# A change to a kernel

A Trainium2 kernel in raw Bass. Each change is traced through the code before it is run; then its result is given, and at the end why.

## The inputs

From the reference program:

~~~python
kernel_name = 'mk_decoder_postln_d2_seqx_r8_7b1a79'
~~~

The reference program's inputs, by name, type and shape:

~~~text
x: float32 [32, 128, 128]
ctx_1024: float32 [32, 77, 128]
fside_Bx16xSxS2_0: float32 [32, 16, 128, 77]
fside_SxS2_0: float32 [128, 77]
mask_BxS2_bf0: bool [32, 77]
L0_attn_wq: float32 [128, 128]
L0_attn_wk: float32 [128, 128]
L0_attn_wv: float32 [128, 128]
L0_attn_wo: float32 [128, 128]
L0_xattn_Wq1: float32 [8, 128, 16]
L0_xattn_Wk1: float32 [8, 128, 16]
L0_xattn_Wv1: float32 [8, 128, 16]
L0_xattn_Wo1: float32 [128, 128]
L0_xattn_Wq2: float32 [8, 128, 16]
L0_xattn_Wk2: float32 [8, 128, 16]
L0_xattn_Wv2: float32 [8, 128, 16]
L0_xattn_Wo2: float32 [128, 128]
L0_xattn_E1: float32 [64, 128]
L0_xattn_D1: float32 [128, 64]
L0_xattn_E2: float32 [64, 128]
L0_xattn_D2: float32 [128, 64]
L0_xattn_g1: float32 [128]
L0_xattn_b1: float32 [128]
L0_xattn_g2: float32 [128]
L0_xattn_b2: float32 [128]
L0_xattn_g3: float32 [128]
L0_xattn_b3: float32 [128]
L0_ffn_router_w: float32 [8, 128]
L0_ffn_router_bias: float32 [8]
L0_ffn_sw1: float32 [128, 256]
L0_ffn_sw3: float32 [128, 256]
L0_ffn_sw2: float32 [256, 128]
L0_ffn_ew1: float32 [8, 128, 128]
L0_ffn_ew2: float32 [8, 128, 128]
L1_attn_ln_w: float32 [128]
L1_attn_ln_b: float32 [128]
L1_attn_W_in: float32 [128, 512]
L1_attn_conv_w: float32 [256, 1, 4]
L1_attn_conv_b: float32 [256]
L1_attn_W_xproj: float32 [256, 40]
L1_attn_W_dt: float32 [8, 256]
L1_attn_b_dt: float32 [256]
L1_attn_A_log: float32 [256, 16]
L1_attn_D_param: float32 [256]
L1_attn_W_out: float32 [256, 128]
L1_xattn_Wq: float32 [128, 128]
L1_xattn_bq: float32 [128]
L1_xattn_Wk: float32 [128, 128]
L1_xattn_bk: float32 [128]
L1_xattn_Wv: float32 [128, 128]
L1_xattn_bv: float32 [128]
L1_xattn_Wo: float32 [128, 128]
L1_xattn_bo: float32 [128]
L1_ffn_gate_W: float32 [8, 128]
L1_ffn_W_gate: float32 [8, 512, 128]
L1_ffn_W_up: float32 [8, 512, 128]
L1_ffn_W_down: float32 [8, 128, 512]
~~~

## The kernel

This version passes the check below. Parts that the changes do not touch are left out, as marked.

~~~python
from contextlib import ExitStack
import concourse.bass as bass
import numpy as np
from concourse import mybir
F32 = mybir.dt.float32
BF16 = mybir.dt.bfloat16
ALU = mybir.AluOpType
ACT = mybir.ActivationFunctionType
AX_X = mybir.AxisListType.X
P = 128
B = 32
D = 128
GB = 4
NG = B // GB
# ... lines 15 to 19 left out
class Core:
# ... lines 21 to 26 left out
    def sems(self, prefix, names):
        made = {n: self.nc.alloc_semaphore(name=prefix + n) for n in names.split()}
        self.phase += made.values()
# ... lines 30 to 35 left out
def group(c, g):
    return c.X[:, bass.ds(g * GB, GB), :]
# ... lines 38 to 64 left out
def pipeline(eng, slot, shift, n, setup, early, prepare, step, end):
    def body(g, par, left):
        for i in range(shift, n):
            step(g, par, i, left)
            for name, stage in prepare.items():
                if left and slot[name] == i:
                    stage(g + 1, 1 - par)
            for name, stage in early.items():
                if left == 2 and slot[name] == i:
                    stage(g + 2, par)
        for i in range(shift):
            if left:
                step(g + 1, 1 - par, i, left)
            for name, stage in end.items():
                if slot[name] == i:
                    stage(g, par)
    setup()
    for stages, g in ((early, 0), (prepare, 0), (early, 1)):
        for stage in stages.values():
# ... lines 84 to 86 left out
    with eng.Fori(0, NG // 2 - 1) as k:
# ... lines 88 to 91 left out
def attention(c, tag, cross, W, wsem, wcount, xsem=None, loads=None):
# ... lines 93 to 96 left out
    UN = 2 * GB
    VB = HG * (32 + DH)
    SCALE = DH ** -0.5
    s = c.sems(tag, "xs xTp xT kp rot q k bd vp v z s_ready mx ma d e sm rr ex rTp ptp pt o_ready oT yp yr y2 xw cs cTp cT am rc amg " + LN_SEMS)
# ... lines 101 to 119 left out
    Y = sb("Y", [P, GB, D])
# ... lines 121 to 130 left out
    def bank(i, rows=P, n=512):
        return PS[0:rows, i, 0:n]
# ... lines 133 to 136 left out
    def schedule(eng, prelude, body):
        prelude()
        with eng.Fori(0, NG // 2 - 1) as i:
# ... lines 140 to 143 left out
    with nc.Block() as block:
        @block.sync
        def _(sp):
            if loads is not None:
                loads(sp)
            if cross:
                sp.dma_start(Cs[:, :, :], c.dram["ctx"][:, 0:GB, :]).then_inc(s["cs"], 16)
                with sp.Fori(1, NG) as g:
# ... lines 152 to 154 left out
        def _(pool):
            def rows(g):
                nc.gpsimd.tensor_copy(Xs[:, :, :], group(c, g)).then_inc(s["xs"], 1)
            def keys(g, par):
                if cross:
                    nc.gpsimd.tensor_tensor(am[:, par], padr[:, bass.ds(g * GB, GB), :], am8[:, :].rearrange("p (o k) -> p o k", o=1).to_broadcast([P, GB, S2]), ALU.add).then_inc(s["amg"], 1)
                    pool.wait_ge(s["k"], g + 1)
                else:
                    pool.wait_ge(s["rot"], g * 4 + 2)
                    nc.gpsimd.tensor_tensor(flat(kT[:, :, :]), R[:, 0, :], R[:, 1, :], ALU.add).then_inc(s["k"], 1)
                    pool.wait_ge(s["k"], g + 1)
                for j in range(HG):
                    nc.gpsimd.tensor_tensor(flat(BD[:, par, j]), flat(kT[:, :, :]), W["hmask"][:, j:j + 1].to_broadcast([D, GB * KL]), ALU.mult).then_inc(s["bd"], 1)
                if not cross:
                    pool.wait_ge(s["rot"], g * 4 + 4)
                    nc.gpsimd.tensor_tensor(QM[:, par, :], R[:, 2, :], R[:, 3, :], ALU.add).then_inc(s["q"], 1)
            def prelude():
# ... lines 172 to 176 left out
                rows(0)
                pool.wait_ge(wsem, wcount)
# ... lines 179 to 183 left out
                keys(0, 0)
# ... lines 185 to 187 left out
                rows(1)
            def body(g, par, left):
                if left:
                    if left == 2:
                        pool.wait_ge(s["xTp"], g + 2)
                        rows(g + 2)
                    keys(g + 1, 1 - par)
                if cross:
                    nc.gpsimd.tensor_tensor(XB[:, :, :], group(c, g), W["bo"][:, :].rearrange("p (o d) -> p o d", o=1).to_broadcast([P, GB, D]), ALU.add).then_inc(s["y2"], 1)
# ... lines 197 to 202 left out
        def _(act):
            def exps(g, u):
                act.wait_ge(s["d"], g * UN + u + 1)
                nc.scalar.activation(E[:, u % 2], DD[:, u % 2], ACT.Exp, scale=SCALE).then_inc(s["e"], 1)
# ... lines 207 to 209 left out
            def values(g, par):
                act.wait_ge(s["vp"], g + 1)
                nc.scalar.copy(V[:, par].rearrange("p m (j c) -> p m j c", c=32 + DH)[:, :, :, 0:DH], bank(AUX).rearrange("p (m j d) -> p m j d", j=HG, d=DH)).then_inc(s["v"], 1)
            def context(g):
                act.wait_ge(s["cTp"], g + 1)
                nc.scalar.copy(flat(cT[:, :, :]), bank(AUX, D, GB * S2)).then_inc(s["cT"], 1)
            def keys(g):
                act.wait_ge(s["kp"], g * 2 + 1)
                act.wait_ge(s["bd"], g * HG)
                nc.scalar.activation(flat(kT[:, :, :]), bank(AUX, D, GB * S2), ACT.Identity, bias=W["bk"][:, 0:1]).then_inc(s["k"], 1)
            def queries(g, par):
                act.wait_ge(s["kp"], g * 2 + 2)
                for gp in range(4):
                    ins = nc.scalar.activation(QM[:, par, gp, :], bank(AUX), ACT.Identity, scale=W["gmask"][:, gp:gp + 1], bias=bqm[:, gp:gp + 1])
                ins.then_inc(s["q"], 1)
# ... lines 225 to 227 left out
            def slot(g, u, left):
# ... lines 229 to 231 left out
                if u + 1 < UN or left:
                    act.wait_ge(s["sm"], g * UN + u)
                    exps(g + (u + 1) // UN, (u + 1) % UN)
            def prelude():
                act.wait_ge(wsem, wcount)
# ... lines 237 to 239 left out
                if cross:
                    context(0)
                    act.wait_ge(s["am"], 3)
                    first_keys()
                    queries(0, 0)
                else:
                    values(0, 0)
                exps(0, 0)
                act.wait_ge(s["ptp"], 1)
                nc.scalar.copy(PT[:, 0], PS[0:KL, 4:6, :].rearrange("p i (h q) -> p (i h) q", q=P)).then_inc(s["pt"], 1)
                exps(0, 1)
                x_transposed(1)
            def body(g, par, left):
                for u in range(1, UN):
                    slot(g, u, left)
                    if left:
                        if cross:
                            if u == 1:
                                context(g + 1)
                            if u == 2:
                                keys(g + 1)
                            if u == 3:
                                queries(g + 1, 1 - par)
                        elif u == 6:
                            values(g + 1, 1 - par)
# ... lines 265 to 272 left out
        def _(dve):
            def less_max(g, par, u):
                hf, b = u % 2, u // 2
                at = g * UN + u + 1
# ... lines 277 to 279 left out
                dve.wait_ge(s["s_ready"], at)
                if not (isinstance(g, int) and g == 0 and u < 2):
                    dve.wait_ge(s["e"], at - 2)
                if cross:
# ... lines 284 to 287 left out
                    dve.wait_ge(s["ma"], at)
                    nc.vector.tensor_reduce(m, d, AX_X, ALU.max).then_inc(s["mx"], 1)
                    dve.wait_ge(s["mx"], at)
                    nc.vector.tensor_tensor(d, d, mb, ALU.subtract).then_inc(s["d"], 1)
                else:
                    nc.vector.tensor_reduce(m, units(hf), AX_X, ALU.max).then_inc(s["mx"], 1)
                    dve.wait_ge(s["mx"], at)
                    nc.vector.tensor_tensor(d, units(hf), mb, ALU.subtract).then_inc(s["d"], 1)
            def sums(g, u):
                dve.wait_ge(s["e"], g * UN + u + 1)
                nc.vector.tensor_reduce(sm[:, u * HU:(u + 1) * HU], E[:, u % 2], AX_X, ALU.add).then_inc(s["sm"], 1)
# ... lines 299 to 303 left out
            def values(g, par):
                dve.wait_ge(s["vp"], g + 1)
                for b in range(GB):
                    ins = nc.vector.tensor_tensor(V[:, par, 4 * b:4 * b + 4].rearrange("p m (j c) -> p m j c", c=32 + DH)[:, :, :, 0:DH],
                                                  PS[0:KL, AUX, b * D:(b + 1) * D].rearrange("p (m j d) -> p m j d", j=HG, d=DH),
                                                  W["bv"][0:KL, :].rearrange("p (m j d) -> p m j d", j=HG, d=DH), ALU.add)
                ins.then_inc(s["v"], 1)
            def prelude():
                dve.wait_ge(wsem, wcount)
# ... lines 313 to 316 left out
                if cross:
                    values(0, 0)
# ... lines 319 to 321 left out
                less_max(0, 0, 0)
                less_max(0, 0, 1)
                sums(0, 0)
                less_max(0, 0, 2)
                sums(0, 1)
                if not cross:
                    rotate(1, 0)
            def body(g, par, left):
                for u in range(2, UN):
                    if u + 1 < UN:
                        less_max(g, par, u + 1)
                        sums(g, u)
                    else:
                        sums(g, u)
                        dve.wait_ge(s["sm"], g * UN + UN)
                        nc.vector.reciprocal(rr[:, :], sm[:, :]).then_inc(s["rr"], 1)
                        if left:
                            less_max(g + 1, 1 - par, 0)
                    if left:
                        if cross:
                            if u == 4:
                                values(g + 1, 1 - par)
# ... lines 344 to 348 left out
                if left:
                    less_max(g + 1, 1 - par, 1)
                    dve.wait_ge(s["rr"], g + 1)
                    sums(g + 1, 0)
                dve.wait_ge(s["yp"], g + 1)
                if cross:
                    dve.wait_ge(s["y2"], g + 1)
                nc.vector.tensor_tensor(flat(Y[:, :, :]), bank(AUX), flat(XB[:, :, :] if cross else group(c, g)), ALU.add).then_inc(s["yr"], 1)
                dve.wait_ge(s["yr"], g + 1)
                ln_stats(dve, nc, Y, ln, s, g + 1)
                if left:
                    less_max(g + 1, 1 - par, 2)
                    sums(g + 1, 1)
                    if left == 2 and not cross:
                        rotate(g + 2, 0)
                ln_apply(dve, nc, group(c, g), Y, ln, s, g + 1, s["xw"])
            schedule(dve, prelude, body)
        @block.tensor
        def _(pe):
# ... lines 368 to 422 left out
            def outputs(g, par, u):
                hf, b = u % 2, u // 2
                pe.wait_ge(s["pt"], g * UN + u + 1)
                if u == 0:
                    pe.wait_ge(s["v"], g + 1)
                for h in [i % 2 * HG + i // 2 for i in range(HU)]:
                    gp, j = 2 * hf + h // HG, h % HG
                    ins = nc.tensor.matmul(PS[32 * gp:32 * gp + 32, OUT, b * P:(b + 1) * P], V[:, par, b * 4 + gp, 32 * j:32 * j + 32], PT[:, u % 2, h, :],
                                           start=(j == 0), stop=(j == HG - 1))
                ins.then_inc(s["o_ready"], 1)
            def prelude():
                pe.wait_ge(wsem, wcount)
# ... lines 435 to 444 left out
                outputs(0, 0, 0)
                transpose_x(1)
            def body(g, par, left):
                for u in range(1, UN):
# ... lines 449 to 473 left out
                    outputs(g, par, u)
# ... lines 475 to 482 left out
                if left:
                    outputs(g + 1, 1 - par, 0)
# ... lines 485 to 490 left out
def linear_attention_block(c, W, wsem, wcount, out):
# ... lines 492 to 496 left out
    LANES = 2
    NI = NG // LANES
# ... lines 499 to 503 left out
    class Lane:
        def __init__(self, i):
            sb = lambda n, sh, dt=F32: c.sb(f"x{i}_" + n, sh, dt, ctx)
            self.i = i
            self.s = c.sems(f"x{i}_", "ys cs cTp cT yTp yT q kv vs mx d e sm rc pk pq a bda sTp sT bm tt o y2 n b "
                            "d1 hs d2 x " + LN_SEMS)
            self.Y = sb("Y", [P, GB, D])
            self.Y2 = sb("Y2", [P, GB, D])
            self.YT = sb("YT", [D, T])
            self.Cs = sb("Cs", [S2, GB, D])
            self.cT = sb("cT", [D, GB, S2])
            self.DD = sb("DD", [P, 2, GB, D])
            self.E = sb("E", [P, 2, GB, D])
            self.mx = sb("mx", [P, 2, GB * H])
            self.sm = sb("sm", [P, 2, GB * H])
            self.V = sb("V", [P, GB, D])
            self.BDA = sb("BDA", [D, GB, D])
            self.sT = sb("sT", [D, T])
            self.TT = sb("TT", [P, 2, GB * 4, W16])
            self.hs = sb("hs", [HID, T])
            self.ln = {k: (v if k in ("half", "eps") else sb("ln_" + k, v.shape)) for k, v in c.ln.items()}
        def bank(self, k, r=P):
            return PS[0:r, 4 * self.i + k, :]
        def part(self, k, r, b, n=D):
            return PS[r, 4 * self.i + k, b * n:(b + 1) * n]
# ... lines 529 to 540 stand in the diff
            for L in lanes:
                sp.dma_start(L.Cs[:, :, :], c.dram["ctx"][:, L.i * GB:(L.i + 1) * GB, :]).then_inc(L.s["cs"], 16)
            with sp.Fori(1, NI) as g:
                for L in lanes:
                    sp.wait_ge(L.s["cTp"], g)
                    sp.dma_start(L.Cs[:, :, :], c.dram["ctx"][:, bass.ds((g * LANES + L.i) * GB, GB), :]).then_inc(L.s["cs"], 16)
        @block.gpsimd
        def _(pool):
            def keys(k):
                def stage(L, g):
                    K = KL[k]
                    pool.wait_ge(L.s["rc"], g * 2 + k)
                    nc.gpsimd.tensor_tensor(heads(L.DD[0:K, 1]), heads(L.E[0:K, 1]), each(L.sm[0:K, 1, :], K), ALU.mult).then_inc(L.s["pk"], 1)
                return stage
            def rstd(k):
                def stage(L, g):
                    ln_rstd(pool, nc, L.ln, L.s, g * 4 + k)
                return stage
            def setup():
# ... lines 560 to 576 stand in the diff
                act.wait_ge(wsem, wcount)
                act.wait_ge(wp, 2)
                nc.scalar.copy(M[:, :, :], PS[:, 0, 0:2 * D].rearrange("p (i d) -> p i d", i=2)).then_inc(ws, 1)
            def context(L, g):
                act.wait_ge(L.s["cTp"], g + 1)
                nc.scalar.copy(flat(L.cT[:, :, :]), L.bank(2)[:, 0:GB * S2]).then_inc(L.s["cT"], 1)
            def y_transposed(k):
                def stage(L, g):
                    act.wait_ge(L.s["yTp"], g * 3 + k)
                    if k < 3:
                        nc.scalar.copy(L.YT[:, :].rearrange("p (b w a) -> p b w a", b=GB, w=W8), L.bank(3).rearrange("p (b a w) -> p b w a", b=GB, w=W8)).then_inc(L.s["yT"], 1)
                    else:
                        nc.scalar.copy(L.YT[:, :], L.bank(3)).then_inc(L.s["yT"], 1)
                return stage
            def values(k):
                def stage(L, g):
                    act.wait_ge(L.s["kv"], g * 2 + k)
                    nc.scalar.copy(flat(L.V[0:KL[k], :, :]), L.bank(2, KL[k])).then_inc(L.s["vs"], 1)
                return stage
            def exps(k, i):
                def stage(L, g):
                    n = P if i == 0 else KL[k]
                    act.wait_ge(L.s["d"], g * 4 + (2 * k + i - 1))
                    nc.scalar.activation(flat(L.E[0:n, i]), flat(L.DD[0:n, i]), ACT.Exp, scale=DH ** -0.25).then_inc(L.s["e"], 1)
                return stage
            def softmax_transposed(k):
                def stage(L, g):
                    act.wait_ge(L.s["sTp"], g * 2 + k)
                    nc.scalar.copy(L.sT[:, :], L.bank(3)).then_inc(L.s["sT"], 1)
                return stage
# ... lines 607 to 614 stand in the diff
                def stage(L, g):
                    n = P if i == 0 else KL[k]
                    at = g * 4 + (2 * k + i - 1)
                    src = L.bank(i, n).rearrange("p (m d) -> p m d", d=DH)
                    dve.wait_ge(L.s["q" if i == 0 else "kv"], g * 2 + k)
                    nc.vector.tensor_reduce(L.mx[0:n, i, :], src, AX_X, ALU.max).then_inc(L.s["mx"], 1)
                    dve.wait_ge(L.s["mx"], at)
                    nc.vector.tensor_tensor(heads(L.DD[0:n, i]), src, each(L.mx[0:n, i, :], n), ALU.subtract).then_inc(L.s["d"], 1)
                return stage
            def sums(k):
                def stage(L, g):
                    K = KL[k]
                    for i, n in ((0, P), (1, K)):
                        dve.wait_ge(L.s["e"], g * 4 + (2 * k + i - 1))
                        nc.vector.tensor_reduce(L.mx[0:n, i, :], heads(L.E[0:n, i]), AX_X, ALU.add).then_inc(L.s["sm"], 1)
                    dve.wait_ge(L.s["sm"], g * 4 + 2 * k)
                    if K < P:
                        nc.vector.reciprocal(L.sm[:, 0, :], L.mx[:, 0, :])
                    nc.vector.reciprocal(L.sm[0:K, 1, :] if K < P else L.sm[:, :, :], L.mx[0:K, 1, :] if K < P else L.mx[:, :, :]).then_inc(L.s["rc"], 1)
                    dve.wait_ge(L.s["rc"], g * 2 + k)
                    nc.vector.tensor_tensor(heads(L.DD[:, 0]), heads(L.E[:, 0]), each(L.sm[:, 0, :], P), ALU.mult).then_inc(L.s["pq"], 1)
                return stage
            def diagonal(k):
                def stage(L, g):
                    dve.wait_ge(L.s["a"], g * 2 + k)
                    nc.vector.tensor_tensor(L.BDA[:, :, :], bd(L.bank(2)), row(W["bdm"][:, :]), ALU.mult).then_inc(L.s["bda"], 1)
                return stage
            def reshape(k):
                def stage(L, g):
                    dve.wait_ge(L.s["bm"], g * 2 + k)
                    nc.vector.transpose(L.TT[:, :, :, :].rearrange("p w m a -> p m w a"), L.bank(0).rearrange("p (m w a) -> p m w a", w=2, a=W16)).then_inc(L.s["tt"], 1)
                return stage
            def residual(k, done, bk):
                def stage(L, g):
                    dve.wait_ge(L.s[done], g * (1 if k == 3 else 2) + (1 if k == 3 else k))
                    nc.vector.tensor_tensor(flat(L.Y2[:, :, :]), L.bank(bk), flat(L.Y[:, :, :]), ALU.add).then_inc(L.s["y2"], 1)
                    dve.wait_ge(L.s["y2"], g * 4 + k)
                    ln_stats(dve, nc, L.Y2, L.ln, L.s, g * 4 + k)
                return stage
            def post_norm(k):
                def stage(L, g):
                    dve.wait_ge(L.s["mv"], g * 4 + k)
                    for b in range(GB):
                        ins = nc.vector.scalar_tensor_tensor(L.Y2[:, b, :], L.Y2[:, b, :], L.ln["mv"][:, b, 0:1], W[f"g{k}"][:, :], ALU.subtract, ALU.mult)
                    ins.then_inc(L.s["n"], 1)
                    dve.wait_ge(L.s["n"], g * 3 + k)
                    dve.wait_ge(L.s["rs"], g * 4 + k)
                    for b in range(GB):
                        ins = nc.vector.scalar_tensor_tensor(L.Y[:, b, :], L.Y2[:, b, :], L.ln["rs"][:, b:b + 1], W[f"b{k}"][:, :], ALU.mult, ALU.add)
                    ins.then_inc(L.s["b"], 1)
                return stage
            def outer_sum(L, g):
                dve.wait_ge(L.s["b"], g * 3 + 3)
                nc.vector.tensor_tensor(L.Y2[:, :, :], L.Y[:, :, :], group(c, g * LANES + L.i), ALU.add).then_inc(L.s["y2"], 1)
                dve.wait_ge(L.s["y2"], g * 4 + 4)
# ... lines 670 to 677 stand in the diff
                for b in range(GB):
                    ins = nc.tensor.transpose(L.part(k, slice(0, P), b, rows), src[0:rows, b, :], c.identf[0:rows, 0:rows])
                ins.then_inc(L.s[done], 1)
            def context(L, g):
                pe.wait_ge(L.s["cs"], g * 16 + 16)
                transposes(L, 2, L.Cs, "cTp", S2)
            def y_transposed(k):
                def stage(L, g):
                    if k == 1:
                        pe.wait_ge(L.s["ys"], g + 1)
                    else:
                        pe.wait_ge(L.s["b"], g * 3 + (k - 1))
                    transposes(L, 3, L.Y, "yTp")
                return stage
            def queries(k):
                def stage(L, g):
                    pe.wait_ge(L.s["yT"], g * 3 + k)
                    for b in range(GB):
                        q = L.part(0, slice(0, P), b)
                        ins = nc.tensor.matmul(q, L.YT[:, b * P:(b + 1) * P], W[f"wq{k}"][:, :], start=True, stop=k == 2)
                        if k == 1:
                            ins = nc.tensor.matmul(q, c.identb[:, :], W["qmask"][:, :], start=False, stop=True)
                    ins.then_inc(L.s["q"], 1)
                return stage
            def keys_values(k):
                def stage(L, g):
                    pe.wait_ge(L.s["cT"], g + 1)
                    for i in (0, 1):
                        for b in range(GB):
                            src = L.YT[:, b * P:(b + 1) * P] if k == 1 else L.cT[:, b, :]
                            ins = nc.tensor.matmul(L.part(1 + i, slice(0, KL[k]), b), src, W[f"wkv{k}"][:, i, :], start=True, stop=True)
                    ins.then_inc(L.s["kv"], 1)
                return stage
            def softmax_transposed(k):
                def stage(L, g):
                    pe.wait_ge(L.s["pq"], g * 2 + k)
                    transposes(L, 3, L.DD[:, 0], "sTp")
                return stage
            def products(k):
                def stage(L, g):
                    K = KL[k]
                    pe.wait_ge(L.s["pk"], g * 2 + k)
                    pe.wait_ge(L.s["vs"], g * 2 + k)
                    for b in range(GB):
                        ins = nc.tensor.matmul(L.part(2, slice(0, P), b), L.DD[0:K, 1, b, :], L.V[0:K, b, :], start=True, stop=True)
                    ins.then_inc(L.s["a"], 1)
                return stage
            def outputs(k):
                def stage(L, g):
                    pe.wait_ge(L.s["sT"], g * 2 + k)
                    pe.wait_ge(L.s["bda"], g * 2 + k)
                    for b in range(GB):
                        ins = nc.tensor.matmul(L.part(0, slice(0, P), b), L.sT[:, b * P:(b + 1) * P], L.BDA[:, b, :], start=True, stop=True)
                    ins.then_inc(L.s["bm"], 1)
                return stage
            def projection(k):
                def stage(L, g):
                    pe.wait_ge(L.s["tt"], g * 2 + k)
                    for b in range(GB):
                        for hl in (0, 1):
                            for w in (0, 1):
                                rows = L.TT[:, w, 4 * b:4 * b + 4, :].rearrange("p f a -> p (f a)")
                                ins = nc.tensor.matmul(L.part(1, slice(64 * hl, 64 * hl + 64), b), rows, W[f"wo{k}"][:, hl, w, :],
                                                       start=(w == 0), stop=(w == 1))
                    ins.then_inc(L.s["o"], 1)
                return stage
            def setup():
                pe.wait_ge(wsem, wcount)
                for i in (1, 2):
                    nc.tensor.matmul(PS[:, 0, (i - 1) * D:i * D], W[f"e{i}"][:, :], W[f"d{i}"][:, :], start=True, stop=True).then_inc(wp, 1)
                pe.wait_ge(ws, 1)
            def hidden(L, g):
                pe.wait_ge(L.s["yT"], g * 3 + 3)
                nc.tensor.matmul(L.bank(1), M[:, 0, :], L.YT[:, :], start=True, stop=True).then_inc(L.s["d1"], 1)
            def mlp_output(L, g):
                pe.wait_ge(L.s["hs"], g + 1)
# ... lines 754 to 761 stand in the diff
    n = sel.shape[1]
    idx = t["idx"][:, :].rearrange("p (o e) -> p o e", o=1).to_broadcast([P, n, 8])
    bc = lambda ap: ap.rearrange("p (n o) -> p n o", o=1).to_broadcast([P, n, 8])
    at = 0
    def step(ins):
        nonlocal at
        at += 1
        ins.then_inc(s["t"], 1)
        dve.wait_ge(s["t"], base + at)
    for src, oh in ((sel, t["oh1"]), (t["sel2"][:, :, :], t["oh2"])):
        step(nc.vector.tensor_reduce(t["m"][:, :], src, AX_X, ALU.max))
        step(nc.vector.tensor_tensor(t["key"][:, :, :], src, bc(t["m"][:, :]), ALU.is_equal))
        step(nc.vector.tensor_tensor(t["key"][:, :, :], t["key"][:, :, :], idx, ALU.mult))
        step(nc.vector.tensor_reduce(t["m"][:, :], t["key"][:, :, :], AX_X, ALU.max))
        step(nc.vector.tensor_tensor(oh[:, :, :], t["key"][:, :, :], bc(t["m"][:, :]), ALU.is_equal))
        if oh is t["oh1"]:
            step(nc.vector.scalar_tensor_tensor(t["sel2"][:, :, :], oh[:, :, :], -BIG, src, ALU.mult, ALU.add))
TOP2 = 11
def routed_ffn(c, W, wsem, wcount, out):
    nc, X, PS = c.nc, c.X, c.PS
    NE, SC = 8, 2
    SH = 2
    SLOT = {"stats": 0, "rstd": 0, "norm": 1, "gate": 2, "other": 2, "product": 2, "activate": 3, "route1": 3, "route2": 5, "route3": 6, "route4": 6,
            "shared": 6, "start": 7, "x_T": 5, "x_copy": 7, "rows": 6}
# ... lines 786 to 796 left out
    for n in ("key", "sel2", "oh1", "oh2", "ss"):
# ... lines 798 to 806 left out
    def first(g, e):
        return isinstance(g, int) and g == 0 and e < 2
    with nc.Block() as block:
        @block.gpsimd
        def _(pool):
            def rows(g, par):
                if not isinstance(g, int) or g > 0:
                    pool.wait_ge(s["xTp"], g)
                nc.gpsimd.tensor_copy(Xs[:, :, :], group(c, g)).then_inc(s["xs"], 1)
            def rstd(g, par):
                ln_rstd(pool, nc, ln, s, g + 1)
            pipeline(pool, SLOT, SH, NE, lambda: None, {"rows": rows}, {}, lambda g, par, e, left: None, {"rstd": rstd})
        @block.scalar
        def _(act):
# ... lines 821 to 828 left out
            def step(g, par, e, left):
                act.wait_ge(s["ep"], g * NE + e + 1)
                if not first(g, e):
                    act.wait_ge(s["ey"], g * NE + e - 1)
                nc.scalar.activation(G[:, e % 2, :], bank(6 + e % 2), ACT.Gelu).then_inc(s["ge"], 1)
            pipeline(act, SLOT, SH, NE, lambda: act.wait_ge(wsem, wcount), {"x_copy": x_copy}, {"activate": activate}, step, {})
        @block.vector
        def _(dve):
            def route(part):
                def stage(g, par):
                    base = {1: 0, 2: 3, 3: 3 + TOP2, 4: 3 + TOP2 + 6}[part]
                    k = base
# ... lines 841 to 852 left out
                    if part == 3:
                        step(nc.vector.tensor_tensor(t["key"][:, :, :], t["oh1"][:, :, :], t["oh2"][:, :, :], ALU.add))
                        step(nc.vector.tensor_tensor(t["ss"][:, :, :], t["key"][:, :, :], sc[:, :, :], ALU.mult))
# ... lines 856 to 859 left out
                    if part == 4:
# ... lines 861 to 863 left out
                        step(nc.vector.tensor_tensor(t["key"][:, :, :], t["key"][:, :, :], bc(den[:, 3, :]), ALU.mult))
                        step(nc.vector.tensor_tensor(comb[:, par], t["ss"][:, :, :], t["key"][:, :, :], ALU.add))
# ... lines 866 to 871 left out
            def start(g, par):
                dve.wait_ge(s["y0"], g + 1)
                nc.vector.tensor_tensor(flat(Acc[:, par]), bank(2), flat(group(c, g)), ALU.add).then_inc(s["acc0"], 1)
# ... lines 875 to 883 left out
            def norm(g, par):
                ln_apply(dve, nc, group(c, g), Acc[:, par], ln, s, g + 1, s["x"])
            pipeline(dve, SLOT, SH, NE, lambda: dve.wait_ge(wsem, wcount), {},
# ... lines 887 to 889 left out
        def _(pe):
# ... lines 891 to 918 left out
            def hidden(g, par, e):
                if not first(g, e):
                    pe.wait_ge(s["ge"], g * NE + e - 1)
                nc.tensor.matmul(bank(6 + e % 2), W["ew1"][:, e, :], xT[:, par, :], start=True, stop=True).then_inc(s["ep"], 1)
            def step(g, par, e, left):
                if isinstance(g, int) and g == 0 and e == 0:
                    hidden(0, 0, 0)
                    hidden(0, 0, 1)
                pe.wait_ge(s["ge"], g * NE + e + 1)
                if not first(g, e):
# ... lines 929 to 932 left out
                if e + 2 < NE:
                    hidden(g, par, e + 2)
                elif left:
                    hidden(g + 1, 1 - par, e + 2 - NE)
            pipeline(pe, SLOT, SH, NE, lambda: pe.wait_ge(wsem, wcount), {"x_T": transpose}, {"gate": gate, "other": other, "shared": shared}, step, {})
    c.end_phase(ctx)
PHASES[3] = routed_ffn
def state_space(c, W, wsem, wcount, out):
    nc, X, PS = c.nc, c.X, c.PS
    CH, NS, DC = 2, 16, 4
    NI = NS * CH
    ND = 4
    SH = 8
    s = c.sems("m_", "A cw wc xp0 z0 nm n xnp xnT xpc z zc sz u dtp dtr bcp hi r sp dv ab e w l t m dt du "
                     "B C dA dBu h Cs hC yacc y1 y2 yp r2 x " + LN_SEMS + " ist imv ilv irs")
# ... lines 948 to 960 left out
    L = sb("L", [P, CH, T])
# ... lines 962 to 970 left out
    ln, iln = c.ln, {k: (c.sb("m_i" + k, v.shape, F32, ctx) if k not in ("half", "eps") else v) for k, v in c.ln.items()}
# ... lines 972 to 974 left out
    SLOT = {"gated": 3, "output": 0, "residual": 5, "rstd": 4, "norm": 7, "project_z": 8, "z_copy": 14, "project_x": 10, "silus": 17, "dt_b_c": 15,
            "parts": 21, "rest": 19, "middle": 20, "last": 20, "dt": 18, "dt_bias": 24, "one_more": 23, "logs": 26,
            "rounding": 23, "softplus": 25, "inputs": 26, "inner_stats": 11, "inner_rstd": 12, "inner_norm": 18, "xn_T": 23, "xn_copy": 28}
    def first(g, i, depth):
        return isinstance(g, int) and g == 0 and i < depth
    with nc.Block() as block:
        @block.sync
        def _(sp):
            sp.dma_start(Wc[:, :, :], c.dram["w4_cwr"]).then_inc(s["cw"], 16)
        @block.gpsimd
        def _(pool):
            def setup():
                nc.gpsimd.memset(nm[:, 2, :], -1.0)
                nc.gpsimd.memset(xnT[:, :, 0:DC - 1], 0.0).then_inc(s["xp0"], 1)
                nc.gpsimd.memset(dA[:, :, :, 0:1], 0.0).then_inc(s["z0"], 1)
                pool.wait_ge(wsem, wcount)
                pool.wait_ge(s["xp0"], 1)
                pool.wait_ge(s["cw"], 16)
                nc.gpsimd.tensor_tensor(Wc[:, :, :], Wc[:, :, :], W["win"][:, 0:CH * P].rearrange("p (o e) -> p o e", o=1).to_broadcast([D, DC, CH * P]), ALU.mult).then_inc(s["wc"], 1)
# ... lines 994 to 1004 left out
            def step(g, par, i, left):
                n = i // CH
                pool.wait_ge(s["h"], g * NI + i + 1)
                pool.wait_ge(s["Cs"], g * NS + n + 1)
                if not first(g, i, ND):
                    pool.wait_ge(s["yacc"], g * NI + i - ND + 1)
# ... lines 1011 to 1013 left out
            pipeline(pool, SLOT, SH, NI, setup, {"inner_rstd": inner_norm}, {"inputs": inputs}, step, {"rstd": norm})
        @block.scalar
        def _(act):
            def setup():
                act.wait_ge(wsem, wcount)
                act.wait_ge(s["xp0"], 1)
                act.wait_ge(s["z0"], 1)
                nc.scalar.activation(A[:, :, :], W["alog"][:, :, :], ACT.Exp).then_inc(s["A"], 1)
                act.wait_ge(s["A"], 1)
                nc.scalar.activation(A[:, :, :], A[:, :, :], ACT.Copy, scale=-1.0).then_inc(s["A"], 1)
                act.wait_ge(s["A"], 2)
# ... lines 1025 to 1059 left out
            def step(g, par, i, left):
# ... lines 1061 to 1063 left out
                if not first(g, i, ND):
                    act.wait_ge(s["h"], g * NI + i - ND + 1)
                nc.scalar.activation(dA[:, i % ND, :, 1:P], bl(DT[:, par, ch, :])[:, :, 1:P], ACT.Exp, scale=A[:, ch, n:n + 1]).then_inc(s["dA"], 1)
                if ch == 1:
                    act.wait_ge(s["C"], g * NS + n + 1)
                    if not first(g, n, ND):
                        act.wait_ge(s["hC"], g * NI + CH * (n - ND + 1))
                    nc.scalar.copy(Cs[:, n % ND, :], bank(3)).then_inc(s["Cs"], 1)
            pipeline(act, SLOT, SH, NI, setup, {"inner_norm": inner_norm, "xn_copy": normalised}, {"z_copy": z_copied, "silus": silus, "parts": parts, "dt_bias": step_sizes, "logs": logs}, step, {})
        @block.vector
        def _(dve):
            def setup():
                dve.wait_ge(wsem, wcount)
                dve.wait_ge(s["xp0"], 1)
                dve.wait_ge(s["z0"], 1)
            def stats(g, par):
                ln_stats(dve, nc, group(c, g), iln, si, g + 1)
# ... lines 1081 to 1087 left out
            def last(g, par):
# ... lines 1089 to 1104 left out
            def step(g, par, i, left):
# ... lines 1106 to 1108 left out
                if ch == 0:
                    dve.wait_ge(s["B"], g * NS + n + 1)
                    if not first(g, n, 1):
                        dve.wait_ge(s["h"], g * NI + i - 1)
                u = 4 if ch == 0 else 1 + n % 2
                nc.vector.tensor_tensor(bank(u), bank(1 + n % 2), DU[:, par, ch, :], ALU.mult).then_inc(s["dBu"], 1)
                dve.wait_ge(s["dBu"], g * NI + i + 1)
                dve.wait_ge(s["dA"], g * NI + i + 1)
                if not first(g, i, ND):
                    dve.wait_ge(s["hC"], g * NI + i - ND + 1)
                nc.vector.tensor_tensor_scan(hst[:, i % ND, :], dA[:, i % ND].rearrange("p b l -> p (b l)"), bank(u), 0.0, ALU.mult, ALU.add).then_inc(s["h"], 1)
            def gated(g, par):
                dve.wait_ge(s["yacc"], g * NI + NI)
# ... lines 1122 to 1124 left out
                nc.vector.tensor_tensor(YG[:, :, :], YG[:, :, :], SZ[:, par], ALU.mult).then_inc(s["y2"], 1)
            def residual(g, par):
                dve.wait_ge(s["yp"], g + 1)
                nc.vector.scalar_tensor_tensor(flat(Xn[:, :, :]), flat(group(c, g)), 2.0, bank(7), ALU.mult, ALU.add).then_inc(s["r2"], 1)
                dve.wait_ge(s["r2"], g + 1)
                ln_stats(dve, nc, Xn, ln, s, g + 1)
            def norm(g, par):
                ln_apply(dve, nc, group(c, g), Xn, ln, s, g + 1, s["x"])
            pipeline(dve, SLOT, SH, NI, setup, {"inner_stats": stats},
                     {"rest": rest, "middle": middle, "last": last, "one_more": one_more, "rounding": rounding, "softplus": softplus}, step,
                     {"gated": gated, "residual": residual, "norm": norm})
        @block.tensor
        def _(pe):
            def setup():
                pe.wait_ge(wsem, wcount)
                pe.wait_ge(s["wc"], 1)
# ... lines 1141 to 1171 left out
            def spread_b(g, par, n):
                if n == 0:
                    pe.wait_ge(s["sp"], g * 3 + 3)
                if not first(g, n, 2):
                    pe.wait_ge(s["h"], g * NI + CH * (n - 1))
                nc.tensor.matmul(bank(1 + n % 2), W["sel"][:, n:n + 1].to_broadcast([96, P]), hi[:, par, :], start=True, stop=True).then_inc(s["B"], 1)
            def spread_c(g, par, n):
                if n == 0:
                    pe.wait_ge(s["sp"], g * 3 + 3)
                if not first(g, n, 1):
                    pe.wait_ge(s["Cs"], g * NS + n)
                nc.tensor.matmul(bank(3), W["sel"][:, NS + n:NS + n + 1].to_broadcast([96, P]), hi[:, par, :], start=True, stop=True).then_inc(s["C"], 1)
            def step(g, par, i, left):
# ... lines 1185 to 1200 left out
                pe.wait_ge(s["hC"], g * NI + i + 1)
                nc.tensor.matmul(bank(5 + ch), c.identf[:, :], hC[:, i % ND, :], start=(n == 0), stop=(n == NS - 1)).then_inc(s["yacc"], 1)
            def output(g, par):
                pe.wait_ge(s["y2"], g + 1)
# ... lines 1205 to 1208 left out
            pipeline(pe, SLOT, SH, NI, setup, {"xn_T": transposed}, {"project_z": project_z, "project_x": project_x, "dt_b_c": dt_b_c, "dt": step_sizes}, step,
# ... lines 1210 to 1212 left out
def context_attention(c, W, wsem, wcount, out):
    attention(c, "k_", True, W, wsem, wcount)
PHASES[5] = context_attention
def sinkhorn_ffn(c, W, wsem, wcount, out):
    nc, X, PS = c.nc, c.X, c.PS
    NE, F, ITERS, SK_EPS = 8, 512, 20, 0.05
# ... lines 1219 to 1221 left out
    RB = 4
# ... lines 1223 to 1231 left out
    gs = list(c.sems("e_", " ".join(f"g{i}" for i in range(RB))).values())
    ys = list(c.sems("e_", " ".join(f"y{i}" for i in range(RB))).values())
    yl = list(c.sems("e_", " ".join(f"l{i}" for i in range(RB))).values())
# ... lines 1235 to 1243 left out
    for n, (sh, dt) in late_weights().items():
        W[n] = sb("w_" + n, sh, dt)
    for n in ("key", "sel2", "oh1", "oh2"):
# ... lines 1247 to 1270 left out
    rows = lambda ap: ap.rearrange("p (b o) -> p b o", o=1).to_broadcast([P, B, NE])
# ... lines 1272 to 1277 left out
    with nc.Block() as block:
        @block.sync
        def _(sp):
# ... lines 1281 to 1283 left out
            for n in late_weights():
                full = tuple(slice(None) for _ in W[n].shape)
                sp.dma_start(W[n][full], c.dram[f"w6_{n}"]).then_inc(s["we" if n in ("wg", "wu", "wd") else "wl"], 16)
            for i in range(NT - RB, NT):
                sp.wait_ge(ys[i % RB], landed(i))
# ... lines 1289 to 1296 left out
            for g in range(NG):
# ... lines 1298 to 1300 left out
                sp.dma_start(out[g * GB:(g + 1) * GB, :, :].rearrange("b p d -> p b d"), group(c, g)).then_inc(s["out"], 16)
            sp.wait_ge(s["out"], 16 * NG)
        @block.gpsimd
        def _(pool):
# ... lines 1305 to 1309 left out
            def scatter(i):
                pool.wait_ge(s["yc"], i + 1)
                nc.gpsimd.indirect_dma_start(out=YD[:, :], out_offset=bass.IndirectOffsetOnAxis(ap=ids[:, i:i + 1], axis=0),
                                             in_=Yo[:, i % RB, :], in_offset=None).then_inc(ys[i % RB], 16)
# ... lines 1314 to 1324 left out
        def _(act):
            act.wait_ge(wsem, wcount)
# ... lines 1327 to 1361 left out
        def _(dve):
            dve.wait_ge(wsem, wcount)
# ... lines 1364 to 1400 left out
            at = 0
            def step(ins):
                nonlocal at
                at += 1
                ins.then_inc(s["v"], 1)
                dve.wait_ge(s["v"], at)
# ... lines 1407 to 1449 left out
            def y_copy(i):
                dve.wait_ge(s["y"], i + 1)
                if i >= RB:
                    dve.wait_ge(ys[i % RB], landed(i - RB))
                nc.vector.tensor_copy(Yo[:, i % RB, :], PS[:, YB, 0:D]).then_inc(s["yc"], 1)
            for i in range(NT + 3):
# ... lines 1456 to 1459 left out
                if 0 <= i - 3 < NT:
                    y_copy(i - 3)
            for g in range(NG):
# ... lines 1463 to 1474 left out
                ln_apply(dve, nc, group(c, g), Acc[:, g % 2], ln, sl, g + 1, s["x"])
        @block.tensor
        def _(pe):
            pe.wait_ge(wsem, wcount)
# ... lines 1479 to 1555 left out
def plan_weights():
    return {
        1: {"wq": [D, D], "wqp": [D, D], "wk": [D, D], "wkp": [D, D], "wv": [D, D], "wo": [D, D],
            "cos": [D, P], "sin": [D, P], "hmask": [D, 4], "cmask": ([P, P], BF16)},
        2: {"wq1": [D, D], "wkv1": [D, 2, D], "wo1": [D, 2, 2, D], "wq2": [D, D], "wkv2": [D, 2, D], "wo2": [D, 2, 2, D],
            "e1": [64, D], "d1": [64, D], "e2": [64, D], "d2": [64, D], "bdm": [D, D], "qmask": ([P, D], BF16),
# ... lines 1562 to 1572 left out
def program(nc, dram, out):
    ctx = ExitStack()
    with ctx:
# ... lines 1576 to 1582 left out
        rows = P * (2 * B + 4)
        c.XD, c.YD = (nc.dram_tensor(n, (rows, D), F32).ap() for n in ("token_rows", "expert_rows"))
        plan = {ph: ws for ph, ws in plan_weights().items() if ph <= UPTO}
        Ws, sem, count = {}, {}, {}
        for ph, ws in plan.items():
            Ws[ph] = {}
            for n, sh in ws.items():
                sh, dt = sh if isinstance(sh, tuple) else (sh, F32)
                Ws[ph][n] = c.sb(f"w{ph}_{n}", sh, dt)
# ... lines 1592 to 1596 left out
        def load(sp, ph):
            for n, t in Ws[ph].items():
                full = tuple(slice(None) for _ in t.shape)
                sp.dma_start(t[full], dram[f"w{ph}_{n}"]).then_inc(sem[ph], 16)
# ... lines 1601 to 1604 left out
        with nc.Block() as block:
            @block.sync
            def _(sp):
# ... lines 1608 to 1612 left out
            def _(dve):
# ... lines 1614 to 1619 left out
        if UPTO < 6:
            s_out = c.sem("stored")
            with nc.Block() as block:
                @block.sync
                def _(sp):
                    sp.dma_start(out.rearrange("b p d -> p b d"), c.X[:, :, :]).then_inc(s_out, 16)
                    sp.wait_ge(s_out, 16)
def layout(a):
# ... lines 1628 to 1645 left out
    order = np.array([4 * (i % 2) + i // 2 for i in range(8)])
    head = lambda m: m[order].transpose(1, 0, 2).reshape(D, D)
    for k in (1, 2):
        w[f"w2_wq{k}"] = head(a[f"L0_xattn_Wq{k}"])
        w[f"w2_wkv{k}"] = np.stack([head(a[f"L0_xattn_Wk{k}"]), head(a[f"L0_xattn_Wv{k}"])], 1)
        wo = a[f"L0_xattn_Wo{k}"].T.reshape(4, 2, 16, D)
# ... lines 1652 to 1655 left out
        w[f"w2_wo{k}"] = z.reshape(D, 2, 2, D)
# ... lines 1657 to 1667 left out
    w["w3_sw2"] = a["L0_ffn_sw2"].reshape(2, P, D).transpose(1, 0, 2)
    w["w3_ew1"], w["w3_ew2"] = a["L0_ffn_ew1"].transpose(1, 0, 2), a["L0_ffn_ew2"].transpose(1, 0, 2)
    ch = lambda m: m.reshape(2, P, -1).transpose(1, 0, 2)
# ... lines 1671 to 1686 left out
    w["w6_wd"] = a["L1_ffn_W_down"].transpose(2, 0, 1).reshape(4, P, 8, D).transpose(1, 2, 0, 3).reshape(P, 32, D)
# ... lines 1688 to 1692 left out
def kernel(**inputs):
    import concourse.bacc as _bacc
    from concourse.bass_utils import run_bass_kernel_spmd as _run
    a = {k: np.asarray(v) for k, v in inputs.items()}
    lay = layout(a)
    need = ["x", "ctx", "identf", "identb"] + [f"w{ph}_{n}" for ph, ws in plan_weights().items() for n in ws] + ["w4_cwr"] + [f"w6_{n}" for n in late_weights()]
# ... lines 1699 to 1708 left out
~~~

## The check

Each version is built for the chip and then run in the instruction-level simulator with its race detector on. The run must end, and the outputs must be finite and agree with the reference within bounds. A version can fail by a data race, a semaphore race, a deadlock, NaN or inf, wrong values, a read of memory that it has not written, or a refusal by the build. The simulator fills memory that was never written with NaN and refuses most reads of bytes that still belong to an earlier tile.

## Change 1, to the kernel above

~~~diff
--- before.py
+++ after.py
@@ -529,12 +529,23 @@
     lanes = [Lane(i) for i in range(LANES)]
     wp, ws = c.sems("x_", "wp ws").values()
     M = c.sb("x_M", [D, 2, HID], F32, ctx)
-    def run(eng, setup, stages):
+    PERIOD = 36
+    ATTEND = {"y_T": 0, "y_copy": 1, "queries": 1.5, "keys_values": 1.6, "max_q": 2.5, "max_k": 3, "exp_q": 4, "exp_k": 4.5, "values": 4.6, "sums": 5, "keys": 5.5,
+              "soft_T": 6, "products": 6.5, "soft_copy": 6.6, "diagonal": 7, "outputs": 7.5, "reshape": 8.5, "projection": 9, "residual": 10, "rstd": 11, "post": 11.5}
+    LAST = {"y_T": 26, "y_copy": 27, "hidden": 27.5, "silu": 28.3, "mlp": 29, "residual": 30, "rstd": 31, "post": 31.5, "outer_sum": 33, "rows": 33.5, "outer_rstd": 34, "outer_norm": 35}
+    def run(setup, attend, last, context=None):
         setup()
-        with eng.Fori(0, NI) as g:
-            for stage in stages:
-                for L in lanes:
-                    stage(L, g)
+        due = []
+        for g in range(NI):
+            for L in lanes:
+                base = g * PERIOD + L.i * PERIOD / LANES
+                if context:
+                    due.append((base + context[0], L, g, context[1]))
+                for k in (1, 2):
+                    due += [(base + 13 * (k - 1) + ATTEND[n], L, g, make(k)) for n, make in attend.items()]
+                due += [(base + LAST[n], L, g, stage) for n, stage in last.items()]
+        for _, L, g, stage in sorted(due, key=lambda d: d[0]):
+            stage(L, g)
     with nc.Block() as block:
         @block.sync
         def _(sp):
@@ -560,17 +571,10 @@
                 for L in lanes:
                     nc.gpsimd.tensor_copy(L.Y[:, :, :], X[:, L.i * GB:(L.i + 1) * GB, :]).then_inc(L.s["ys"], 1)
             def rows(L, g):
-                pool.wait_ge(L.s["y2"], g * 4 + 4)
-                nc.gpsimd.tensor_copy(L.Y[:, :, :], group(c, g * LANES + (L.i + LANES))).then_inc(L.s["ys"], 1)
-            stages = [keys(1), rstd(1), keys(2), rstd(2), rstd(3)]
-            setup()
-            with pool.Fori(0, NI - 1) as g:
-                for stage in stages + [rows, rstd(4)]:
-                    for L in lanes:
-                        stage(L, g)
-            for stage in stages + [rstd(4)]:
-                for L in lanes:
-                    stage(L, NI - 1)
+                if g + 1 < NI:
+                    pool.wait_ge(L.s["y2"], g * 4 + 4)
+                    nc.gpsimd.tensor_copy(L.Y[:, :, :], group(c, (g + 1) * LANES + L.i)).then_inc(L.s["ys"], 1)
+            run(setup, {"keys": keys, "rstd": rstd}, {"rstd": rstd(3), "rows": rows, "outer_rstd": rstd(4)})
         @block.scalar
         def _(act):
             def setup():
@@ -607,8 +611,8 @@
             def hidden(L, g):
                 act.wait_ge(L.s["d1"], g + 1)
                 nc.scalar.activation(L.hs[:, :], L.bank(1), ACT.Silu).then_inc(L.s["hs"], 1)
-            attend = lambda k: [y_transposed(k), exps(k, 0), exps(k, 1), values(k), softmax_transposed(k)]
-            run(act, setup, [context] + attend(1) + attend(2) + [y_transposed(3), hidden])
+            run(setup, {"y_copy": y_transposed, "exp_q": lambda k: exps(k, 0), "exp_k": lambda k: exps(k, 1), "values": values, "soft_copy": softmax_transposed},
+                {"y_copy": y_transposed(3), "silu": hidden}, (-0.5, context))
         @block.vector
         def _(dve):
             def less_max(k, i):
@@ -670,8 +674,10 @@
                 ln_stats(dve, nc, L.Y2, L.ln, L.s, g * 4 + 4)
             def outer_norm(L, g):
                 ln_apply(dve, nc, group(c, g * LANES + L.i), L.Y2, L.ln, L.s, g * 4 + 4, L.s["x"])
-            attend = lambda k: [less_max(k, 0), less_max(k, 1), sums(k), diagonal(k), reshape(k), residual(k, "o", 1), post_norm(k)]
-            run(dve, lambda: dve.wait_ge(wsem, wcount), attend(1) + attend(2) + [residual(3, "d2", 3), post_norm(3), outer_sum, outer_norm])
+            run(lambda: dve.wait_ge(wsem, wcount),
+                {"max_q": lambda k: less_max(k, 0), "max_k": lambda k: less_max(k, 1), "sums": sums, "diagonal": diagonal, "reshape": reshape,
+                 "residual": lambda k: residual(k, "o", 1), "post": post_norm},
+                {"residual": residual(3, "d2", 3), "post": post_norm(3), "outer_sum": outer_sum, "outer_norm": outer_norm})
         @block.tensor
         def _(pe):
             def transposes(L, k, src, done, rows=P):
@@ -754,8 +760,9 @@
                 for b in range(GB):
                     ins = nc.tensor.matmul(L.part(3, slice(0, P), b), L.hs[:, b * P:(b + 1) * P], M[:, 1, :], start=True, stop=True)
                 ins.then_inc(L.s["d2"], 1)
-            attend = lambda k: [y_transposed(k), queries(k), keys_values(k), softmax_transposed(k), products(k), outputs(k), projection(k)]
-            run(pe, setup, [context] + attend(1) + attend(2) + [y_transposed(3), hidden, mlp_output])
+            run(setup, {"y_T": y_transposed, "queries": queries, "keys_values": keys_values, "soft_T": softmax_transposed, "products": products, "outputs": outputs,
+                        "projection": projection},
+                {"y_T": y_transposed(3), "hidden": hidden, "mlp": mlp_output}, (-1, context))
     c.end_phase(ctx)
 PHASES[2] = linear_attention_block
 def top2(dve, nc, sel, t, s, base):
~~~

### Trace

1. The hunks, in order.
 - `run`: the runtime `Fori` over g is replaced by a Python list of (due, L, g, stage), sorted by due. PERIOD is 36, and lane 1 is shifted by 18.
 - Pool: the two-part loop becomes one `run`. `rows` gets a Python guard `g + 1 < NI` and the index `(g + 1) * LANES + L.i`. It touches L.Y, X, `ys` and `y2`.
 - Scalar, vector and tensor: stage lists become dictionaries keyed into ATTEND and LAST. `context` is given at -0.5 (scalar) and -1 (tensor).
 - No buffer, bank, shape or semaphore formula changes. The sync block stays as it was.

2. Names and calls. NG = 8 and LANES = 2, so NI = 4 and g takes 0..3 as Python ints. Every attend key passed (`y_T`, `queries`, `keys_values`, `soft_T`, `products`, `outputs`, `projection`; `y_copy`, `exp_q`, `exp_k`, `values`, `soft_copy`; `max_q`, `max_k`, `sums`, `diagonal`, `reshape`, `residual`, `post`; `keys`, `rstd`) is in ATTEND. Every last key is in LAST. `make(k)` is called inside the comprehension, so there is no late binding of k. The sort uses only d[0], so stages are never compared. Integer g reaches `bass.ds(g * GB, GB)` and `wait_ge`, both of which take ints in other printed stages, such as `rows(0)` in `attention`.

3. Does the order within one lane change on any engine?
 - PE, old: context, then y_T, queries, keys_values, soft_T, products, outputs, projection for k=1 and 2, then y_T, hidden, mlp. New dues: -1; 0, 1.5, 1.6, 6, 6.5, 7.5, 9; 13 to 22; 26, 27.5, 29; the next context is at 35. It is the same sequence.
 - Scalar: -0.5; 1, 4, 4.5, 4.6, 6.6; 14 to 19.6; 27, 28.3; next 35.5. The same.
 - Vector: 2.5, 3, 5, 7, 8.5, 10, 11.5; 15.5 to 24.5; 30, 31.5, 33, 35. The same.
 - Pool: 5.5, 11, 18.5, 24, 31, 33.5, 34, with `rows` before `rstd(4)`, and no `rows` at g = 3. The same.
 Only the interleaving of the two lanes differs, so each lane's counts stay as they were.

4. Can a new interleaving deadlock? Each wait needs a producer with a smaller due, since every engine issues by due.
 - Attend: y_T 0 → y_copy 1 → queries 1.5 → max_q 2.5 → exp_q 4 → sums 5; keys_values 1.6 → max_k 3 → exp_k 4.5 → sums 5; keys_values → values 4.6; sums → keys 5.5 and soft_T 6; products 6.5 waits `pk` (5.5) and `vs` (4.6); soft_copy 6.6; diagonal 7 waits `a` (6.5); outputs 7.5 waits `sT` and `bda`; reshape 8.5, projection 9, residual 10, rstd 11, post 11.5.
 - The k=2 y_T at 13 waits `b` from 11.5. The last y_T at 26 waits `b` from 24.5. Then 27, 27.5, 28.3, 29, 30, 31, 31.5, 33, 34, 35 rise.
 - `rows` at 33.5 waits `y2` from outer_sum at 33, and the next y_T at 36 waits its `ys`.
 All edges rise strictly, so no cycle follows, ties between lanes included.

5. Does the unchanged sync loop fit? It issues lane 0 and lane 1 alternately: at g=1 it waits cTp0 ≥ 1 (due -1), then cTp1 ≥ 1 (due 17); at g=2, cTp0 ≥ 2 (due 35), then cTp1 ≥ 2 (due 53). Lane 0's context g=2 is due 71, after 53. The queue's demand rises in the same order. Each lane has one DMA in flight per `cs`, and `g * 16 + 16` is the full increment, which the Trainium skill's DMA page says is what shows that all data landed. Closed.

6. Numbers for the counted waits. `y2`: residuals 1, 2, 3 and outer_sum give 4 per g, so `rows` at g=0 waits 4 and at g=2 waits 12. `ys`: setup gives 1, rows g=0 gives 2, and y_T at g=1 waits 2. At g=3 no rows runs and y_T waits 4 = 1 + 3. `d` and `e` at g=1, k=2, i=1: 4 + 4 = 8, the eighth increment. `b` at g=3: 9 + 3 = 12. Each of these is raised by one engine in one fixed order.

7. Do the lanes now collide? `bank` is `4 * self.i + k`, so lane 0 has banks 0..3 and lane 1 has 4..7. The Trainium skill's PSUM page makes a collision a matter of one bank and quadrant; the lanes share none. Each Lane allocates its own Y, Y2, DD, E, TT and ln arrays; shared `half` and `eps` are not among the re-created ones. X groups are `g * 2 + L.i`, disjoint. M is copied from bank 0 in setup, and PE stops at `pe.wait_ge(ws, 1)` before lane 0 uses bank 0 or either lane reads M.

8. Does the early context overwrite live data? PE context for g+1 (due 35) writes bank 2. Its last reader is diagonal(2), due 20; `projection` waits `tt` from the later reshape on the same vector chain, and reshape waits `bm`, whose outputs waited `bda`. Thus diagonal has finished. The scalar copy into cT waits `cTp`, posted after keys_values(2), which PE finished earlier: the tensor page states that matmuls complete in program order. V is similarly held by the `a` chain.

9. `rows` on pool at 33.5 overwrites L.Y. Readers: outer_sum is covered by `y2`. PE's y_T(3) is covered because residual(3) waits `d2`, which follows it. It reads X group (g+1)*2+i, which outer_norm of g does not write; the same lane's outer_norm g+1 comes only after `ys` feeds a full iteration. Nothing is open.

10. Could the old order between lanes have supplied a needed gap on one engine? The vector page names a semaphore among the things that remove a stale read-after-write there. `less_max` waits `mx`, `sums` waits `sm` and `rc`, `post_norm` waits `n`, residual waits `y2`, outer_sum waits `b`. residual(2) reading Y from post(1) is covered through PE's wait on `b` and then `o`. The insides of `ln_stats`, `ln_rstd` and `ln_apply` are left out; their counters are per lane and their order is unchanged.

11. Forecast: a pass. The riskiest access is the early context transposes into bank 2 beside the other lane's stages; the chain `bda` → `bm` → `tt`, closed by `pe.wait_ge(L.s["tt"], g * 2 + k)`, keeps it ordered. The remaining doubt lies in unprinted helpers.

Verdict before the run: it passes the check (chance of passing: 92 in 100).

### Result

The version passed the check. It also gave the right result on a Trainium2 chip.

## Why change 1 passed

A near version deadlocked:

~~~text
DeadlockException: Deadlock detected!
simulate(): machine quiescent with 76 timeline(s) still parked — deadlock:
  core 0 I-19930: parked on SemWait { wait: SyncWait { sync_type: semaphore, id: 111, ant_name: Some("x0_cTp"), wait_mode: sem_ge_reg, wait_value: None, wait_reg: Some("SP_SP___fori_2032_i_snap_2035") }, receive_overhead_ns: 0 }
  core 0 I-2070: parked on SemWait { wait: SyncWait { sync_type: semaphore, id: 122, ant_name: Some("x0_rc"), wait_mode: sem_ge_imm, wait_value: Some(2), wait_reg: None }, receive_overhead_ns: 35 }
[cut]
~~~

From that version to this one (the hunks that bear on the fault; 2 others are left out):

~~~diff
--- before.py
+++ after.py
@@ -530,15 +530,21 @@
     wp, ws = c.sems("x_", "wp ws").values()
     M = c.sb("x_M", [D, 2, HID], F32, ctx)
-    def weave(first, second):
-        order = sorted([(i / len(first), 0, i) for i in range(len(first))] + [(i / len(second), 1, i) for i in range(len(second))])
-        for _, which, i in order:
-            (first, second)[which][i]()
-    def run(setup, first, second):
+    PERIOD = 36
+    ATTEND = {"y_T": 0, "y_copy": 1, "queries": 1.5, "keys_values": 1.6, "max_q": 2.5, "max_k": 3, "exp_q": 4, "exp_k": 4.5, "values": 4.6, "sums": 5, "keys": 5.5,
+              "soft_T": 6, "products": 6.5, "soft_copy": 6.6, "diagonal": 7, "outputs": 7.5, "reshape": 8.5, "projection": 9, "residual": 10, "rstd": 11, "post": 11.5}
+    LAST = {"y_T": 26, "y_copy": 27, "hidden": 27.5, "silu": 28.3, "mlp": 29, "residual": 30, "rstd": 31, "post": 31.5, "outer_sum": 33, "rows": 33.5, "outer_rstd": 34, "outer_norm": 35}
+    def run(setup, attend, last, context=None):
         setup()
-        at = lambda stages, lane, g: [lambda stage=stage: stage(lanes[lane], g) for stage in stages]
-        weave(at(first, 0, 0), [])
+        due = []
         for g in range(NI):
-            weave(at(second, 0, g), at(first, 1, g))
-            weave(at(first, 0, g + 1) if g + 1 < NI else [], at(second, 1, g))
+            for L in lanes:
+                base = g * PERIOD + L.i * PERIOD / LANES
+                if context:
+                    due.append((base + context[0], L, g, context[1]))
+                for k in (1, 2):
+                    due += [(base + 13 * (k - 1) + ATTEND[n], L, g, make(k)) for n, make in attend.items()]
+                due += [(base + LAST[n], L, g, stage) for n, stage in last.items()]
+        for _, L, g, stage in sorted(due, key=lambda d: d[0]):
+            stage(L, g)
     with nc.Block() as block:
         @block.sync
@@ -669,6 +675,8 @@
             def outer_norm(L, g):
                 ln_apply(dve, nc, group(c, g * LANES + L.i), L.Y2, L.ln, L.s, g * 4 + 4, L.s["x"])
-            attend = lambda k: [less_max(k, 0), less_max(k, 1), sums(k), diagonal(k), reshape(k), residual(k, "o", 1), post_norm(k)]
-            run(lambda: dve.wait_ge(wsem, wcount), attend(1), attend(2) + [residual(3, "d2", 3), post_norm(3), outer_sum, outer_norm])
+            run(lambda: dve.wait_ge(wsem, wcount),
+                {"max_q": lambda k: less_max(k, 0), "max_k": lambda k: less_max(k, 1), "sums": sums, "diagonal": diagonal, "reshape": reshape,
+                 "residual": lambda k: residual(k, "o", 1), "post": post_norm},
+                {"residual": residual(3, "d2", 3), "post": post_norm(3), "outer_sum": outer_sum, "outer_norm": outer_norm})
         @block.tensor
         def _(pe):
@@ -753,6 +761,7 @@
                     ins = nc.tensor.matmul(L.part(3, slice(0, P), b), L.hs[:, b * P:(b + 1) * P], M[:, 1, :], start=True, stop=True)
                 ins.then_inc(L.s["d2"], 1)
-            attend = lambda k: [y_transposed(k), queries(k), keys_values(k), softmax_transposed(k), products(k), outputs(k), projection(k)]
-            run(setup, [context] + attend(1), attend(2) + [y_transposed(3), hidden, mlp_output])
+            run(setup, {"y_T": y_transposed, "queries": queries, "keys_values": keys_values, "soft_T": softmax_transposed, "products": products, "outputs": outputs,
+                        "projection": projection},
+                {"y_T": y_transposed(3), "hidden": hidden, "mlp": mlp_output}, (-1, context))
     c.end_phase(ctx)
 PHASES[2] = linear_attention_block
~~~

The order of the two lanes' stages on each engine could most easily have broken. The rule, read from the code: an engine issues its list in order, so a wait can stall the other lane's stage queued behind it, and all the engines' lists must fit one common order.

The near version spaced stages by each engine's own list length (`i / len(first)`, `i / len(second)`). At g = 0 on the tensor engine, lane 0's `softmax_transposed(2)` sat at 3/10 and lane 1's `keys_values(1)` at 3/8. On the vector engine, lane 1's `less_max(1, 1)` sat at 1/7, ahead of lane 0's `sums(2)` at 2/11. The first waits for `pq` from `sums(2)`, which is behind `less_max(1, 1)`, which waits for `kv` from the stage behind the first: a cycle. Without `sums(2)`, `rc` never reaches 2, which matches I-2070 parked on `x0_rc` at 2, likely in pool `keys(2)`. SP's wait on `x0_cTp` is likely downstream.

Here `sorted(due, key=lambda d: d[0])` applies one set of times on all engines, and each cross-engine wait has an earlier producer. Lane 0's `sums` is due at 18 and `soft_T` at 19, before lane 1's `keys_values` at 19.6 and `max_k` at 21.

The trace in hindsight. Step 4 decided it: it tested each wait for a producer with a smaller due, which is the property the near version lacked. Step 5 did the same for the sync queue, where the contexts come at 17, 35, 53 and 71. Step 11 named the bank 2 transposes as the riskiest access; the chain it cites does hold, but the near version's run shows that the order between lanes was the more fragile point. The pass also settles step 10's doubt about the unprinted insides of `ln_stats`, `ln_rstd` and `ln_apply` for this order, and the chip gave the right result for this version.

To carry over. When two independent chains are interleaved on several in-order engines, check that every engine's list follows one common order in which each wait's producer comes first; spacing stages by each engine's own list length does not ensure it.
